# Vision tower: patch embedding, state-space scan, attention and routed experts

A Trainium2 kernel in raw Bass, and a series of changes to it. Each change is traced through the code, then its result is given.

The kernel runs eight images of 144 tokens through a state-space layer, an attention layer and eight capacity-limited experts. Each phase is a loop of eight slots built by `run_slots`, with the first and last slot peeled and the six between them in a `Fori` loop of two slots per trip. `tensor` writes matmuls into `ps`, `vector` and `scalar` evacuate and transform them, `pool` computes powers and residual sums and issues the scatters, and `sync` moves weights, rows and results. Residuals go to `ysum` through the single buffer `base`, and expert outputs are scatter-added into `ysum` from the two-slot buffer `og`. All order between engines comes from counted semaphores, with each DMA adding 16.

## The inputs

The reference program's inputs, by name, type and shape:

~~~text
x: float32 [8, 3, 96, 96]
L0_tok_w: float32 [192, 3, 8, 8]
L0_tok_b: float32 [192]
L0_attn_W_in: float32 [192, 902]
L0_attn_conv_w: float32 [512, 4]
L0_attn_conv_b: float32 [512]
L0_attn_dt_bias: float32 [6]
L0_attn_A_log: float32 [6]
L0_attn_D: float32 [6]
L0_attn_norm_w: float32 [384]
L0_attn_W_out: float32 [384, 192]
L0_ffn_ln1_w: float32 [192]
L0_ffn_ln1_b: float32 [192]
L0_ffn_ln2_w: float32 [192]
L0_ffn_ln2_b: float32 [192]
L0_ffn_attn_qkv_w: float32 [192, 576]
L0_ffn_attn_qkv_b: float32 [576]
L0_ffn_attn_proj_w: float32 [192, 192]
L0_ffn_attn_proj_b: float32 [192]
L0_ffn_w_g: float32 [192, 8]
L0_ffn_exp_fc_w: float32 [8, 192, 768]
L0_ffn_exp_fc_b: float32 [8, 1, 768]
L0_ffn_exp_proj_w: float32 [8, 768, 192]
L0_ffn_exp_proj_b: float32 [8, 1, 192]
~~~

## The kernel

This version passes the check below. Parts that the changes do not touch are left out, as marked.

~~~python
from contextlib import ExitStack
import concourse.bass as bass
from concourse import mybir
ALU = mybir.AluOpType
ACT = mybir.ActivationFunctionType
F32 = mybir.dt.float32
BF16 = mybir.dt.bfloat16
I32 = mybir.dt.int32
AX = mybir.AxisListType
IMAGES = 8
CHANNELS, SIDE, PATCH = 3, 96, 8
GRID = SIDE // PATCH
TOKENS = GRID * GRID
T = TOKENS // 2
TILES = 2 * IMAGES
D = 192
HALF = D // 2
NTOK = IMAGES * TOKENS
D_INNER = 2 * D
HEADS, HEAD = 6, 64
STATE = 64
NCH = (D_INNER + 2 * STATE) // 128
TAPS = 4
D_PROJ = 2 * D_INNER + 2 * STATE + HEADS
AHEADS, AHEAD = 12, 16
PAD = 32
GROUPS = AHEADS // 4
EXPERTS = 8
CAP = 360
CHUNK = CAP // 3
FF = 4 * D
FT = FF // 128
ROW = D + EXPERTS + 1
GATE0, TOKCOL = D, D + EXPERTS
SLOTS = EXPERTS * CAP
OUT_OF_RANGE = 8192.0
EPS = 1e-5
QMAX = 127.0
MAGIC = 12582912.0
assert CAP == int(2 * 1.25 * NTOK // EXPERTS) and CAP % 2 == 0 and NTOK == TILES * T
def tower(nc, a, out):
    with ExitStack() as ctx:
        def sb(name, shape, dt=F32):
            return ctx.enter_context(nc.sbuf_tensor(name, shape, dt))
        def over(arena, at, shape, dt=F32):
            names = "abcdef"[:len(shape) - 1]
            size = 1
            for n in shape[1:]:
                size *= n
            end = at + (size if dt == F32 else size // 2)
            view = arena[0:shape[0], at:end]
            if dt != F32:
                view = view.bitcast(dt)
            return view.rearrange(f"p ({' '.join(names)}) -> p {' '.join(names)}", **dict(zip(names, shape[1:]))), end
        def sem(name):
            return ctx.enter_context(nc.semaphore(name))
        xslots = nc.dram_tensor("xslots", [SLOTS, ROW], F32, kind="Internal").ap()
        ysum = nc.dram_tensor("ysum", [NTOK + CAP, D], F32, kind="Internal").ap()
        ps = ctx.enter_context(nc.psum_tensor("ps", [128, 8, 512], F32))
# ... lines 60 to 190 left out
        g1 = sb("g1", [T, TILES, EXPERTS])
        g2 = sb("g2", [T, TILES, EXPERTS])
        fill = sb("fill", [CHUNK, 3, ROW])
        xs = sb("xs", [CHUNK, 2, 3, ROW])
        ob = sb("ob", [CHUNK, 3, D])
        og = sb("og", [CHUNK, 2, 3, D])
        s_x = sem("s_x")
        s_w = sem("s_w")
        s_par = sem("s_par")
        s_part = sem("s_part")
        s_moeb = sem("s_moeb")
        s_fillx = sem("s_fillx")
        s_const = sem("s_const")
        s_pad = sem("s_pad")
        s_padb = sem("s_padb")
        s_prep = sem("s_prep")
        s_fcbT = sem("s_fcbT")
        s_fcb = sem("s_fcb")
        s_absmax = sem("s_absmax")
        s_absall = sem("s_absall")
        s_scale = sem("s_scale")
        s_rnd = sem("s_rnd")
        s_q = sem("s_q")
        s_qT = sem("s_qT")
        s_qTe = sem("s_qTe")
# ... lines 216 to 242 left out
        s_xsT = sem("s_xsT")
        s_cb = sem("s_cb")
        s_cbm = sem("s_cbm")
        s_dtx = sem("s_dtx")
        s_mix = sem("s_mix")
        s_y = sem("s_y")
        s_yg = sem("s_yg")
        s_ysq = sem("s_ysq")
        s_wo = sem("s_wo")
        s_msq = sem("s_msq")
        s_rms = sem("s_rms")
        s_h1 = sem("s_h1")
        s_conv_step = sem("s_conv_step")
        s_y_step = sem("s_y_step")
# ... lines 257 to 303 left out
        s_og = sem("s_og")
        s_add = sem("s_add")
        s_out = sem("s_out")
        s_rmsp = sem("s_rmsp")
# ... lines 308 to 310 left out
        s_tokcol = sem("s_tokcol")
        s_relay = sem("s_relay")
        s_ew = [sem("s_ew0"), sem("s_ew1")]
        s_ex = [sem("s_ex0"), sem("s_ex1")]
        def bc(ap, n):
            return ap.unsqueeze(len(ap.shape)).to_broadcast(list(ap.shape) + [n])
        def bc_at(ap, at, n):
            v = ap.unsqueeze(at)
            s = list(v.shape)
            s[at] = n
            return v.to_broadcast(s)
        def imgs(t, i):
            return t[:, bass.ds(i * 2, 2), :]
        def tile(t, i, j):
            return t[:, bass.ds(i * 2 + j, 1), :].rearrange("t o d -> t (o d)")
        def run_slots(eng, slot):
            slot(0, 0, True, False)
            with eng.Fori(1, IMAGES - 2, 2) as i:
                slot(i, 1, False, False)
                slot(i + 1, 0, False, False)
            slot(7, 1, False, True)
        class Chain:
            def __init__(self, eng, s, i, per):
                self.eng, self.s, self.i, self.per, self.n = eng, s, i, per, 0
            def __call__(self, ins):
                self.n += 1
                ins.then_inc(self.s, 1)
                self.eng.wait_ge(self.s, self.i * self.per + self.n)
            def close(self):
                assert self.n == self.per, (self.n, self.per)
        block = ctx.enter_context(nc.Block())
        NPAR, NPART = 6, 11
        @block.sync
        def _(sp):
            def load(dst, src, s):
                sp.dma_start(dst, src).then_inc(s, 16)
            for c in range(2):
                load(xin[:, c, 0:NTOK // 2], a["patches"][c * HALF:(c + 1) * HALF, 0:NTOK // 2], s_x)
            load(win[:], a["L0_attn_W_in"].rearrange("(c p) n -> p c n", p=HALF), s_par)
            load(cw[:], a["L0_attn_conv_w"].rearrange("(c p) k -> p c k", p=128), s_par)
            load(cb[:], a["conv_b"], s_par)
            load(dskip[:], a["d_skip"], s_par)
            load(normw[:], a["norm_w"], s_par)
            load(wout[:], a["L0_attn_W_out"].rearrange("(c p) n -> p c n", p=128), s_par)
            load(wqkv[:], a["L0_ffn_attn_qkv_w"].rearrange("(c p) n -> p c n", p=HALF), s_part)
            sp.wait_ge(s_const, 1)
            load(ysum[NTOK:NTOK + CAP, :].rearrange("(c p) d -> p c d", p=CHUNK), fill[:, :, 0:D], s_based)
            sp.wait_ge(s_padb, 1)
            for g in range(4):
                load(qkb[PAD * g:PAD * g + AHEAD, :, :], a["qk_b"][g], s_part)
            load(ln1w[:], a["ln1_w"], s_part)
            load(ln1b[:], a["ln1_b"], s_part)
            load(fcb[:], a["fc_b"], s_part)
            load(projw[:], a["L0_ffn_attn_proj_w"].rearrange("(c p) n -> p c n", p=HALF), s_part)
            load(wg[:], a["L0_ffn_w_g"].rearrange("(c p) n -> p c n", p=HALF), s_part)
            load(vb[:], a["L0_ffn_attn_qkv_b"][2 * D:3 * D].rearrange("(o d) -> o d", o=1).to_broadcast([T, D]), s_part)
            load(pjb[:], a["L0_ffn_exp_proj_b"].rearrange("e o d -> o (e d)").to_broadcast([CHUNK, EXPERTS * D]), s_moeb)
            def load_weights(e, p):
                load(fcw[:, p, :, :], a["L0_ffn_exp_fc_w"][e].rearrange("(c p) f -> p c f", p=HALF), s_ew[p])
                load(pjw[:, p, :, :], a["L0_ffn_exp_proj_w"][e].rearrange("(f p) d -> p f d", p=128), s_ew[p])
            with sp.Fori(0, IMAGES - 1, 2) as i:
                for p in range(2):
                    sp.wait_ge(s_xc, i + p + 1)
                    load(cT[:, :], xc[STATE:128, p, NCH - 1, :], s_cT)
            sp.wait_ge(s_wo, IMAGES)
            load_weights(0, 0)
            load_weights(1, 1)
            with sp.Fori(0, IMAGES - 1, 2) as i:
                for p in range(2):
                    sp.wait_ge(s_base, i + p + 1)
                    load(ysum[bass.ds((i + p) * TOKENS, TOKENS), :].rearrange("(j t) d -> t j d", t=T), base[:], s_based)
            def load_rows(e, p):
                load(xs[:, p, :, :], xslots[bass.ds(e * CAP, CAP), :].rearrange("(c p) n -> p c n", p=CHUNK), s_ex[p])
            sp.wait_ge(s_scat, 16 * 2 * TILES)
            load_rows(0, 0)
            load_rows(1, 1)
            with sp.Fori(0, EXPERTS - 3, 2) as e:
                for p in range(2):
                    sp.wait_ge(s_pj, e + p + 1)
                    fw = a["L0_ffn_exp_fc_w"][bass.ds(e + (p + 2), 1)].rearrange("o (c p) f -> p (o c) f", p=HALF)
                    pw = a["L0_ffn_exp_proj_w"][bass.ds(e + (p + 2), 1)].rearrange("o (f p) d -> p (o f) d", p=128)
                    load(fcw[:, p, :, :], fw, s_ew[p])
                    load(pjw[:, p, :, :], pw, s_ew[p])
                    sp.wait_ge(s_add, (e + p + 1) * 48)
                    load_rows(e + (p + 2), p)
            sp.wait_ge(s_add, EXPERTS * 48)
            load(out.rearrange("b t d -> (b t) d"), ysum[0:NTOK, :], s_out)
            sp.wait_ge(s_out, 16)
        @block.scalar
        def _(act):
            def load(dst, src, s):
                act.dma_start(dst, src).then_inc(s, 16)
            act_f = nc.scalar.activation
            for c in range(2):
                load(xin[:, c, NTOK // 2:], a["patches"][c * HALF:(c + 1) * HALF, NTOK // 2:], s_x)
            load(win_tok[:], a["patch_w"].rearrange("(c p) d -> p c d", p=HALF), s_w)
            for dst, name in ((tokb, "L0_tok_b"), (dtb, "L0_attn_dt_bias"), (alog, "L0_attn_A_log"),
                              (ln2w, "L0_ffn_ln2_w"), (ln2b, "L0_ffn_ln2_b"), (projb, "L0_ffn_attn_proj_b")):
                load(dst[:], a[name].rearrange("(o d) -> o d", o=1).to_broadcast(list(dst.shape)), s_w)
            act.wait_ge(s_w, 16 * 7)
            act_f(aexp[:], alog[:], ACT.Exp).then_inc(s_aexp, 1)
# ... lines 412 to 418 left out
            act.wait_ge(s_dtT, 1)
            act_f(dtT[:].rearrange("h (n t) -> h n t", n=3), ps[0:HEADS, 2:5, 0:NTOK // 3], ACT.Copy).then_inc(s_dtTe, 1)
            act.wait_ge(s_dabs, 1)
            act_f(dexp[:], dabs[:], ACT.Exp, scale=-1.0).then_inc(s_dexp, 1)
            act.wait_ge(s_donep, 1)
            act_f(dlog[:], donep[:], ACT.Ln).then_inc(s_dlog, 1)
            def square(m):
                act.wait_ge(s_yg, m + 1)
                act_f(ysq[:], yg[:], ACT.Square).then_inc(s_ysq, 1)
            def ssm_slot(i, p, first, last):
                act.wait_ge(s_proj, i * 3 + 2)
                act.wait_ge(s_conv, i)
# ... lines 431 to 434 left out
                act_f(decay[:].rearrange("s k h t -> s k (h t)"), ps[0:T, 5:8, 0:HEADS * T], ACT.Exp).then_inc(s_decay, 1)
                if not first:
                    square(i - 1)
                act.wait_ge(s_proj, i * 3 + 3)
# ... lines 439 to 444 left out
            def att_ao(m):
                act.wait_ge(s_aoT, m + 1)
                act_f(aoT[:], ps[0:HALF, 4, 0:2 * TOKENS].rearrange("k (c t) -> k c t", c=2), ACT.Copy).then_inc(s_aoTe, 1)
            def att_x2(m):
                act.wait_ge(s_x2T, m + 1)
                act_f(x2T[:], ps[0:HALF, 4, 0:2 * TOKENS].rearrange("k (c t) -> k c t", c=2), ACT.Copy).then_inc(s_x2Te, 1)
            def att_slot(i, p, first, last):
                act.wait_ge(s_xhT, i + 1)
                for c in range(2):
                    ins = act_f(xT[:, c, :], ps[0:HALF, 4, c * TOKENS:(c + 1) * TOKENS], ACT.Identity,
                                bias=ln1b[:, c:c + 1], scale=ln1w[:, c:c + 1])
                ins.then_inc(s_xT, 1)
                if not first:
                    att_ao(i - 1)
                for c in range(GROUPS):
                    act.wait_ge(s_sub, i * 3 + (c + 1))
                    act_f(probs[:, c], probs[:, c], ACT.Exp).then_inc(s_exp, 1)
                    act.wait_ge(s_pT, i * 3 + (c + 1))
                    act_f(probsT[:, c].rearrange("s (b g) k t -> s b (g k t)", b=2),
                          ps[0:T, 5:7, 0:6 * T], ACT.Copy).then_inc(s_pTe, 1)
                    if c == 0 and not first:
                        att_x2(i - 1)
            run_slots(act, att_slot)
# ... lines 468 to 470 left out
            act_f(pexp[:], pdiff[:], ACT.Exp).then_inc(s_pe, 1)
            def exp_slot(e, p, first, last):
                for f in range(FT):
                    if f == 0:
                        act.wait_ge(s_pj, e)
                    act.wait_ge(s_fc, e * FT + (f + 1))
                    act_f(hid[:, f, :], ps[:, 2 + (2 * p + f) % 4, 0:CAP], ACT.Gelu,
                          bias=fcb[:, bass.ds(e * FT + f, 1)]).then_inc(s_gelu, 1)
            run_slots(act, exp_slot)
        @block.gpsimd
        def _(pool):
# ... lines 482 to 489 left out
            g.memset(restart[:], 1.0)
            g.memset(fill[:], 0.0)
            g.memset(onesb[:], 1.0)
            g.memset(onecol[:], 1.0)
# ... lines 494 to 497 left out
            g.memset(qkb[:], 0.0).then_inc(s_padb, 1)
            pool.wait_ge(s_padb, 1)
            for m in (ident, identb):
                g.affine_select(out=m[:], in_=m[:], compare_op=ALU.not_equal, fill=1.0, base=0,
                                pattern=[[-1, 128]], channel_multiplier=1)
            g.affine_select(out=r_le_t[:], in_=r_le_t[:], compare_op=ALU.is_ge, fill=0.0, base=0,
                            pattern=[[1, T]], channel_multiplier=-1)
            g.affine_select(out=r_gt_s[:], in_=r_gt_s[:], compare_op=ALU.is_gt, fill=0.0, base=0,
                            pattern=[[-1, T]], channel_multiplier=1)
            g.affine_select(out=r_lt_t[:], in_=r_lt_t[:], compare_op=ALU.is_gt, fill=0.0, base=0,
                            pattern=[[1, T]], channel_multiplier=-1)
            g.affine_select(out=causal[:, 0:3:2, :], in_=causal[:, 0:3:2, :], compare_op=ALU.is_ge, fill=0.0,
                            base=0, pattern=[[0, 2], [1, T]], channel_multiplier=-1)
            g.affine_select(out=maskneg[:, 0:3:2, :], in_=maskneg[:, 0:3:2, :], compare_op=ALU.is_ge, fill=-1e30,
                            base=0, pattern=[[0, 2], [-1, T]], channel_multiplier=1)
            g.affine_select(out=restart[:], in_=restart[:], compare_op=ALU.not_equal, fill=0.0,
                            base=0, pattern=[[0, EXPERTS], [1, 2 * TILES]], channel_multiplier=0)
            for e in range(EXPERTS):
                g.memset(revw[:, :, e], float(EXPERTS - e))
            g.iota(fill[:, :, TOKCOL].bitcast(I32), pattern=[[CHUNK, 3]], base=NTOK, channel_multiplier=1
                   ).then_inc(s_const, 1)
            pool.wait_ge(s_const, 1)
            for e in range(EXPERTS):
                pool.dma_start(xslots[e * CAP:(e + 1) * CAP, :].rearrange("(c p) n -> p c n", p=CHUNK), fill[:]
                               ).then_inc(s_fillx, 16)
            pool.wait_ge(s_absmax, 2)
            g.partition_all_reduce(absall[0:HALF, :], absmax[0:HALF, :], HALF, bass.bass_isa.ReduceOp.absmax
                                   ).then_inc(s_absall, 1)
            pool.wait_ge(s_var, 1)
            g.tensor_tensor(rstd_all[:], veps_all[:], minus_half[:], ALU.pow).then_inc(s_rstd, 1)
            pool.wait_ge(s_par, 16 * NPAR)
            g.tensor_tensor(wout[:], wout[:], bc(normw[:], D), ALU.mult)
            pool.wait_ge(s_part, 16 * NPART)
            scale = float(AHEAD) ** -0.5
            for k in range(2):
                for c in range(2):
                    src = wqkv[:, c, k * D:(k + 1) * D].rearrange("p (h d) -> p h d", d=AHEAD)
                    g.tensor_scalar(wqk[:, c, k, :, 0:AHEAD], src, 1.0 if k else scale, None, ALU.mult)
            g.tensor_scalar(qkb[:, 0, :], qkb[:, 0, :], scale, None, ALU.mult).then_inc(s_prep, 1)
            def pow_rms(m):
                pool.wait_ge(s_msq, m + 1)
                g.tensor_tensor(rms[:], msq[:], minus_half[:, 0:2], ALU.pow).then_inc(s_rms, 1)
            pool.wait_ge(s_as, 1)
            def ssm_slot(i, p, first, last):
                pool.wait_ge(s_seg, i)
                for k in range(3):
                    ins = g.tensor_tensor(amask[:, k], bc_at(bc_at(r_le_t[:], 1, HEADS), 1, 2),
                                          bc(asplit[:, k, bass.ds(i * 2, 2), :], T), ALU.mult)
                ins.then_inc(s_amask, 1)
                if not first:
                    pow_rms(i - 1)
            run_slots(pool, ssm_slot)
            pow_rms(IMAGES - 1)
            def rstd_ln(i):
                for n in range(2):
                    pool.wait_ge(s_var1, i * 2 + (n + 1))
                    g.tensor_tensor(rstd[:], veps[:], minus_half[:, 0:2], ALU.pow).then_inc(s_rstd1, 1)
            def after_attention(m):
                pool.wait_ge(s_x1, m + 1)
                pool.wait_ge(s_based, (m + 1) * 16)
                g.tensor_tensor(base[:], x1[:], imgs(h, m), ALU.add).then_inc(s_base, 1)
                pool.wait_ge(s_var2, m + 1)
                g.tensor_tensor(rstd[:], veps[:], minus_half[:, 0:2], ALU.pow).then_inc(s_rstd2, 1)
                pool.wait_ge(s_x2, m + 1)
                g.tensor_copy(xd[:, bass.ds(m * 2, 2), 0:D], x2[:]).then_inc(s_xd, 1)
            rstd_ln(0)
            g.iota(xd[:, :, TOKCOL].bitcast(I32), pattern=[[T, TILES]], base=0, channel_multiplier=1).then_inc(s_tokcol, 1)
            def att_slot(i, p, first, last):
                if not first:
                    after_attention(i - 1)
                if not last:
                    rstd_ln(i + 1)
            run_slots(pool, att_slot)
            after_attention(IMAGES - 1)
            pool.wait_ge(s_gate, 1)
            pool.wait_ge(s_slot, 1)
            pool.wait_ge(s_xd, IMAGES)
            pool.wait_ge(s_tokcol, 1)
            pool.wait_ge(s_fillx, 16 * EXPERTS)
            for n in range(2 * TILES):
                g.indirect_dma_start(out=xslots[:, :],
                                     out_offset=bass.IndirectOffsetOnAxis(ap=slot[:, n:n + 1], axis=0),
                                     in_=xd[:, n % TILES, :], in_offset=None,
                                     bounds_check=SLOTS - 1, oob_is_err=False).then_inc(s_scat, 16)
            pool.wait_ge(s_based, 16 * (IMAGES + 1))
            def exp_slot(e, p, first, last):
                pool.wait_ge(s_relay, e)
                pool.wait_ge(s_og, e + 1)
                pool.wait_ge(s_add, e * 48)
                g.tensor_tensor(sparep[:], onecol[0:1, :], onecol[0:1, :], ALU.mult).then_inc(s_relay, 1)
                for c in range(3):
                    g.indirect_dma_start(out=ysum[:, :],
                                         out_offset=bass.IndirectOffsetOnAxis(
                                             ap=xs[:, p, c, TOKCOL:TOKCOL + 1].bitcast(I32), axis=0),
                                         in_=og[:, p, c, :], in_offset=None, compute_op=ALU.add).then_inc(s_add, 16)
            run_slots(pool, exp_slot)
        @block.vector
        def _(dve):
# ... lines 596 to 649 left out
            link(v.scalar_tensor_tensor(out=amat[:], in0=dt[:], scalar=-1.0, in1=bc_at(aexp[:], 1, TILES),
                                        op0=ALU.mult, op1=ALU.mult))
            link(v.tensor_copy(asplit[:, 0], amat[:]))
            link(v.tensor_tensor(arest[:], amat[:], asplit[:, 0], ALU.subtract))
            link(v.tensor_copy(asplit[:, 1], arest[:]))
            link(v.tensor_tensor(arest[:], arest[:], asplit[:, 1], ALU.subtract))
            v.tensor_copy(asplit[:, 2], arest[:]).then_inc(s_as, 1)
            dve.wait_ge(s_par, 16 * NPAR)
            dve.wait_ge(s_const, 1)
            def gate_y(m, q):
                step = Chain(dve, s_y_step, m, 1)
                dve.wait_ge(s_y, m + 1)
                for c in range(3):
                    ins = v.scalar_tensor_tensor(out=yg[:, c, :], in0=xc[:, q, c, :], scalar=dskip[:, c:c + 1],
                                                 in1=ps[:, 3, c * TOKENS:(c + 1) * TOKENS], op0=ALU.mult, op1=ALU.add)
                step(ins)
                v.tensor_tensor(yg[:], yg[:], sz[:, q], ALU.mult).then_inc(s_yg, 1)
            def residual(m):
                dve.wait_ge(s_wo, m + 1)
                v.tensor_scalar(msq[:], ps[0:T, 4, 400:402], 1.0 / D_INNER, EPS, ALU.mult, ALU.add).then_inc(s_msq, 1)
                dve.wait_ge(s_rms, m + 1)
                for j in range(2):
                    ins = v.scalar_tensor_tensor(out=tile(h, m, j), in0=ps[0:T, 4, j * D:(j + 1) * D],
                                                 scalar=rms[:, j:j + 1], in1=tile(h, m, j), op0=ALU.mult, op1=ALU.add)
                ins.then_inc(s_h1, 1)
            def ssm_slot(i, p, first, last):
                step = Chain(dve, s_conv_step, i, TAPS - 1)
                dve.wait_ge(s_xpad, i + 1)
# ... lines 678 to 690 left out
                ins.then_inc(s_conv, 1)
                if not first:
                    gate_y(i - 1, 1 - p)
                    residual(i - 1)
# ... lines 695 to 698 left out
                ins.then_inc(s_dtx, 1)
                dve.wait_ge(s_cb, i + 1)
                v.tensor_tensor(cbm[:], ps[0:T, 2, TOKENS:TOKENS + 3 * T].rearrange("s (k t) -> s k t", k=3),
                                causal[:], ALU.mult).then_inc(s_cbm, 1)
# ... lines 703 to 708 left out
            def normalise(step, src, dst, s_var_, s_rstd_, count):
                v.memset(spare[:], 0.0)
                v.bn_stats(stats[:, 0, :], src(0))
                step(v.bn_stats(stats[:, 1, :], src(1)))
                v.memset(spare[:], 0.0)
                v.bn_aggr(mv[:, 0, :], stats[:, 0, :])
                step(v.bn_aggr(mv[:, 1, :], stats[:, 1, :]))
                v.tensor_scalar_add(veps[:], mv[:, :, 1], EPS).then_inc(s_var_, 1)
                dve.wait_ge(s_rstd_, count)
                for j in range(2):
                    ins = v.tensor_scalar(dst(j), src(j), mv[:, j, 0:1], rstd[:, j:j + 1], ALU.subtract, ALU.mult)
                return ins
            def enter(i, p):
                step = Chain(dve, s_ln_step, i, 5)
                step(normalise(step, lambda j: tile(h, i, j), lambda j: tile(u, i, j), s_var1, s_rstd1, i * 2 + 1))
                normalise(step, lambda j: tile(u, i, j), lambda j: xh[:, p, j, :], s_var1, s_rstd1, i * 2 + 2
                          ).then_inc(s_xh, 1)
                step.close()
            def after_attention(m):
                step = Chain(dve, s_x1_step, m, 5)
                dve.wait_ge(s_pr, m + 1)
                step(v.tensor_tensor(x1[:], ps[0:T, 4, 0:2 * D].rearrange("t (j d) -> t j d", j=2),
                                     bc_at(projb[:], 1, 2), ALU.add))
                v.tensor_tensor(x1[:], x1[:], imgs(u, m), ALU.add).then_inc(s_x1, 1)
                dve.wait_ge(s_x1, m + 1)
                step(normalise(step, lambda j: x1[:, j, :], lambda j: xh2[:, j, :], s_var2, s_rstd2, m + 1))
                step(v.tensor_tensor(xh2[:], xh2[:], bc_at(ln2w[:], 1, 2), ALU.mult))
                v.tensor_tensor(x2[:], xh2[:], bc_at(ln2b[:], 1, 2), ALU.add).then_inc(s_x2, 1)
                step.close()
            def logits(m):
                dve.wait_ge(s_lgp, m + 1)
                v.tensor_copy(imgs(lg, m), ps[0:T, 4, 0:2 * EXPERTS].rearrange("t (j e) -> t j e", j=2)).then_inc(s_lg, 1)
            def att_slot(i, p, first, last):
                dve.wait_ge(s_qk, i + 1)
                for k, dst in ((0, qs), (1, ks)):
                    v.tensor_tensor(dst[:], ps[:, 5 + k, 0:GROUPS * TOKENS].rearrange("p (c t) -> p c t", c=GROUPS),
                                    bc(qkb[:, k, :], TOKENS), ALU.add)
                dve.wait_ge(s_v, i + 1)
                v.tensor_tensor(vaug[:, :, :, 0:AHEAD],
                                ps[0:T, 7, 0:2 * D].rearrange("t (j h d) -> t j h d", j=2, d=AHEAD),
                                bc_at(vb[:], 1, 2).rearrange("t j (h d) -> t j h d", d=AHEAD), ALU.add).then_inc(s_qkv, 1)
                step = Chain(dve, s_max_step, i, GROUPS)
                for c in range(GROUPS):
                    dve.wait_ge(s_s, i * 3 + (c + 1))
                    v.tensor_reduce(smax[:, :, 0], ps[0:T, 0:4, 0:T], AX.X, ALU.max)
                    step(v.tensor_reduce(smax[:, :, 1], ps[0:T, 0:4, T:3 * T], AX.X, ALU.max))
                    v.tensor_tensor(probs[:, c, :, 0, :], ps[0:T, 0:4, 0:T], bc(smax[:, :, 0], T), ALU.subtract)
                    v.tensor_tensor(probs[:, c, :, 1:3, :].rearrange("t g k s -> t g (k s)"), ps[0:T, 0:4, T:3 * T],
                                    bc(smax[:, :, 1], 2 * T), ALU.subtract).then_inc(s_sub, 1)
                    if c == 0 and not first:
                        after_attention(i - 1)
                step.close()
                if not first:
                    logits(i - 1)
                if not last:
                    enter(i + 1, 1 - p)
                dve.wait_ge(s_pv, i + 1)
                step = Chain(dve, s_ao_step, i, 1)
                pv = ps[0:T, 7, 0:2 * AHEADS * (AHEAD + 1)].rearrange("t (n e) -> t n e", e=AHEAD + 1)
                step(v.reciprocal(rden[:], pv[:, :, AHEAD]))
                v.tensor_tensor(ao[:].rearrange("t j (h d) -> t (j h) d", d=AHEAD), pv[:, :, 0:AHEAD],
                                bc(rden[:], AHEAD), ALU.mult).then_inc(s_ao, 1)
            dve.wait_ge(s_prep, 1)
            dve.wait_ge(s_part, 16 * NPART)
            dve.wait_ge(s_h1, IMAGES)
            enter(0, 0)
            run_slots(dve, att_slot)
            after_attention(IMAGES - 1)
            logits(IMAGES - 1)
            link = Chain(dve, s_r_step, 0, 99)
            dve.wait_ge(s_lg, IMAGES)
            src = lg
            for k in range(2):
# ... lines 782 to 801 left out
            link(v.tensor_reduce(rank[:], rankm[:], AX.X, ALU.add))
            v.tensor_scalar(late[:], rank[:], float(CAP), OUT_OF_RANGE, ALU.is_ge, ALU.mult)
            link(v.scalar_tensor_tensor(out=slotf[:], in0=pick[:].rearrange("t k j -> t (k j)"), scalar=-float(CAP),
                                        in1=rank[:], op0=ALU.mult, op1=ALU.add))
            link(v.scalar_tensor_tensor(out=slotf[:], in0=slotf[:], scalar=float(EXPERTS * CAP), in1=late[:],
                                        op0=ALU.add, op1=ALU.add))
            v.tensor_copy(slot[:], slotf[:]).then_inc(s_slot, 1)
# ... lines 809 to 815 left out
            def rows_out(e, p):
                dve.wait_ge(s_et, e + 1)
                for c in range(2):
                    ins = v.tensor_copy(xsT[:, p, c, :], ps[0:HALF, c, 0:CAP])
                ins.then_inc(s_ete, 1)
            rows_out(0, 0)
            dve.wait_ge(s_moeb, 16)
            def exp_slot(e, p, first, last):
                if not last:
                    rows_out(e + 1, 1 - p)
                dve.wait_ge(s_og, e)
                dve.wait_ge(s_pj, e + 1)
                bias = pjb[:, bass.ds(e * D, D)]
                v.tensor_tensor(ob[:, 0:2, :], ps[0:CHUNK, 6, 0:2 * D].rearrange("s (c d) -> s c d", c=2),
                                bc_at(bias, 1, 2), ALU.add)
                v.tensor_tensor(ob[:, 2, :], ps[0:CHUNK, 7, 0:D], bias, ALU.add).then_inc(s_ob, 1)
                dve.wait_ge(s_ob, e + 1)
                dve.wait_ge(s_relay, e)
                for c in range(3):
                    ins = v.tensor_scalar(og[:, p, c, :], ob[:, c, :], xs[:, p, c, bass.ds(e + GATE0, 1)], None, ALU.mult)
                ins.then_inc(s_og, 1)
            run_slots(dve, exp_slot)
        @block.tensor
        def _(pe):
            mm, tr = nc.tensor.matmul, nc.tensor.transpose
            pe.wait_ge(s_const, 1)
            pe.wait_ge(s_q, 1)
            for b in range(IMAGES):
                if b >= 2:
                    pe.wait_ge(s_h, b - 1)
# ... lines 846 to 861 left out
            pe.wait_ge(s_hnTe, IMAGES)
            n3 = NTOK // 3
            for n in range(3):
                for c in range(2):
                    ins = mm(ps[0:HEADS, 2 + n, 0:n3], win[:, c, D_PROJ - HEADS:D_PROJ], hnT[:, c, n * n3:(n + 1) * n3],
                             start=c == 0, stop=c == 1)
            ins.then_inc(s_dtT, 1)
            pe.wait_ge(s_dtTe, 1)
            for j in range(TILES):
                ins = tr(ps[0:T, 5, j * HEADS:(j + 1) * HEADS], dtT[:, j * T:(j + 1) * T], ident[0:HEADS, 0:HEADS])
            ins.then_inc(s_dtp, 1)
            pe.wait_ge(s_as, 1)
            def scan_out(m, q):
                pe.wait_ge(s_mix, m + 1)
                for hd in range(HEADS):
                    r = slice(64 * (hd % 2), 64 * (hd % 2) + 64)
                    at = (hd // 2) * TOKENS
                    mm(ps[r, 3, at:at + TOKENS], dtx[:, q, 0, hd, :], mix[:, q, 0:2, hd, :], start=True, stop=False)
                    ins = mm(ps[r, 3, at + T:at + TOKENS], dtx[:, q, 1, hd, :], mix[:, q, 2, hd, :], start=False, stop=True)
                ins.then_inc(s_y, 1)
                pe.wait_ge(s_yg, m + 1)
                for j in range(2):
                    for c in range(3):
                        mm(ps[0:T, 4, j * D:(j + 1) * D], yg[:, c, j * T:(j + 1) * T], wout[:, c, :],
                           start=c == 0, stop=c == 2)
                pe.wait_ge(s_ysq, m + 1)
                for j in range(2):
                    for c in range(3):
                        ins = mm(ps[0:T, 4, 400 + j:401 + j], ysq[:, c, j * T:(j + 1) * T], onecol[:, :],
                                 start=c == 0, stop=c == 2)
                ins.then_inc(s_wo, 1)
            def ssm_slot(i, p, first, last):
                pe.wait_ge(s_dtx, i)
                pe.wait_ge(s_cbm, i)
                def project(bank, n, c0):
                    for c in range(n):
                        w = (c0 + c) * 128
                        for k in range(2):
                            ins = mm(ps[:, bank, c * TOKENS:(c + 1) * TOKENS], win[:, k, w:w + 128],
                                     hnT[:, k, bass.ds(i * TOKENS, TOKENS)], start=k == 0, stop=k == 1)
                    ins.then_inc(s_proj, 1)
# ... lines 903 to 916 left out
                ins.then_inc(s_seg, 1)
                if not first:
                    scan_out(i - 1, 1 - p)
                pe.wait_ge(s_xc, i + 1)
# ... lines 921 to 927 left out
                mm(ps[0:T, 2, 2 * TOKENS:2 * TOKENS + T], xc[0:STATE, p, 3, T:TOKENS], cT[:, T:TOKENS],
                   start=True, stop=True).then_inc(s_cb, 1)
            run_slots(pe, ssm_slot)
            scan_out(IMAGES - 1, 1)
            pe.wait_ge(s_prep, 1)
            pe.wait_ge(s_part, 16 * NPART)
            pe.wait_ge(s_h1, IMAGES)
            def att_out_T(m):
                pe.wait_ge(s_ao, m + 1)
                for c in range(2):
                    for j in range(2):
                        at = c * TOKENS + j * T
                        ins = tr(ps[0:HALF, 4, at:at + T], ao[:, j, c * HALF:(c + 1) * HALF], ident[0:T, 0:T])
                ins.then_inc(s_aoT, 1)
            def att_project(m):
                pe.wait_ge(s_aoTe, m + 1)
                for j in range(2):
                    for c in range(2):
                        ins = mm(ps[0:T, 4, j * D:(j + 1) * D], aoT[:, c, j * T:(j + 1) * T], projw[:, c, :],
                                 start=c == 0, stop=c == 1)
                ins.then_inc(s_pr, 1)
            def router_T(m):
                pe.wait_ge(s_x2, m + 1)
                for c in range(2):
                    for j in range(2):
                        at = c * TOKENS + j * T
                        ins = tr(ps[0:HALF, 4, at:at + T], x2[:, j, c * HALF:(c + 1) * HALF], ident[0:T, 0:T])
                ins.then_inc(s_x2T, 1)
            def router(m):
                pe.wait_ge(s_x2Te, m + 1)
                for j in range(2):
                    for c in range(2):
                        ins = mm(ps[0:T, 4, j * EXPERTS:(j + 1) * EXPERTS], x2T[:, c, j * T:(j + 1) * T], wg[:, c, :],
                                 start=c == 0, stop=c == 1)
                ins.then_inc(s_lgp, 1)
            def att_slot(i, p, first, last):
                pe.wait_ge(s_xh, i + 1)
                for c in range(2):
                    for j in range(2):
                        at = c * TOKENS + j * T
                        ins = tr(ps[0:HALF, 4, at:at + T], xh[:, p, j, c * HALF:(c + 1) * HALF], ident[0:T, 0:T])
                ins.then_inc(s_xhT, 1)
                pe.wait_ge(s_xT, i + 1)
                if not first:
                    att_out_T(i - 1)
                    pe.wait_ge(s_pTe, i * 3)
                for k in range(2):
                    for c in range(GROUPS):
                        for f in range(2):
                            w = wqk[:, f, k, 4 * c:4 * c + 4, :].rearrange("p h d -> p (h d)")
# ... lines 978 to 983 left out
                ins.then_inc(s_v, 1)
                if not first:
                    att_project(i - 1)
                def scores(c):
                    pe.wait_ge(s_sub, i * 3 + c)
                    for g in range(4):
                        mm(ps[0:T, g, 0:3 * T], identb[0:T, 0:T], maskneg[:].rearrange("t k s -> t (k s)"),
                           start=True, stop=False)
                    for g in range(4):
                        r = slice(PAD * g, PAD * g + PAD)
                        mm(ps[0:T, g, 0:T], qs[r, c, 0:T], ks[r, c, 0:T], start=False, stop=False)
                        ins = mm(ps[0:T, g, T:3 * T], qs[r, c, T:TOKENS], ks[r, c, :], start=False, stop=True)
                    ins.then_inc(s_s, 1)
# ... lines 997 to 1018 left out
                weigh(0)
                if not first:
                    router_T(i - 1)
                scores(2)
                weigh(1)
                if not first:
                    router(i - 1)
                weigh(2)
            run_slots(pe, att_slot)
            att_out_T_wait = IMAGES - 1
            pe.wait_ge(s_lg, IMAGES - 1)
            att_out_T(att_out_T_wait)
            att_project(IMAGES - 1)
# ... lines 1032 to 1037 left out
            def rows_in(e, p, n):
                pe.wait_ge(s_ex[p], n * 16)
                for c in range(2):
                    for k in range(3):
                        ins = tr(ps[0:HALF, c, k * CHUNK:(k + 1) * CHUNK], xs[:, p, k, c * HALF:(c + 1) * HALF],
                                 ident[0:CHUNK, 0:CHUNK])
                ins.then_inc(s_et, 1)
            pe.wait_ge(s_slot, 1)
            rows_in(0, 0, 1)
            def exp_slot(e, p, first, last):
                half = 1 if first else 4 if last else None
                n = half if half else (e + (1 if p else 2)) // 2
                pe.wait_ge(s_ew[p], n * 32)
                pe.wait_ge(s_ete, e + 1)
                for f in range(FT):
                    if not first or f > 3:
                        pe.wait_ge(s_gelu, e * FT + (f - 3))
                    for c in range(2):
                        ins = mm(ps[:, 2 + (2 * p + f) % 4, 0:CAP], fcw[:, p, c, f * 128:(f + 1) * 128], xsT[:, p, c, :],
                                 start=c == 0, stop=c == 1)
                    ins.then_inc(s_fc, 1)
                if not last:
                    rows_in(e + 1, 1 - p, 1 if first else (e + (3 if p else 2)) // 2)
                pe.wait_ge(s_gelu, e * FT + FT)
                pe.wait_ge(s_ob, e)
                for k in range(3):
                    for f in range(FT):
                        ins = mm(ps[0:CHUNK, 6 + k // 2, (k % 2) * D:(k % 2) * D + D],
                                 hid[:, f, k * CHUNK:(k + 1) * CHUNK], pjw[:, p, f, :], start=f == 0, stop=f == FT - 1)
                ins.then_inc(s_pj, 1)
# ... lines 1068 to 1082 left out
_INS = ["x", "L0_tok_w", "L0_tok_b", "L0_attn_W_in", "L0_attn_conv_w", "L0_attn_conv_b", "L0_attn_dt_bias",
# ... lines 1084 to 1087 left out
_OUTS = [((IMAGES, TOKENS, D), "float32")]
def kernel(**inputs):
# ... lines 1090 to 1095 left out
    for name, x in _layouts({n: inputs[n] for n in _INS}).items():
        x = _np.ascontiguousarray(x)
        arrays[f"in_{name}_dram"] = x
        aps[name] = nc.dram_tensor(f"in_{name}_dram", x.shape, _mybir.dt.from_np(x.dtype), kind="ExternalInput").ap()
    shape, dtype = _OUTS[0]
    out = nc.dram_tensor("out_0_dram", shape, _mybir.dt.from_np(_np.dtype(dtype)), kind="ExternalOutput").ap()
# ... lines 1102 to 1105 left out
~~~

## The check

Each version is built for the chip and then run in the instruction-level simulator with its race detector on. The run must end, and the outputs must be finite and agree with the reference within bounds. A version can fail by a data race (a PSUM bank conflict among them), a semaphore race, a deadlock, NaN or inf, wrong values, a read of memory that it has not written, or a refusal by the build. The simulator fills memory that was never written with NaN and refuses most reads of bytes that still belong to an earlier tile.

## Change 1, to the kernel above

~~~diff
--- before.py
+++ after.py
@@ -200,6 +200,7 @@
         s_part = sem("s_part")
         s_moeb = sem("s_moeb")
         s_fillx = sem("s_fillx")
+        s_filly = sem("s_filly")
         s_const = sem("s_const")
         s_pad = sem("s_pad")
         s_padb = sem("s_padb")
@@ -353,8 +354,6 @@
             load(normw[:], a["norm_w"], s_par)
             load(wout[:], a["L0_attn_W_out"].rearrange("(c p) n -> p c n", p=128), s_par)
             load(wqkv[:], a["L0_ffn_attn_qkv_w"].rearrange("(c p) n -> p c n", p=HALF), s_part)
-            sp.wait_ge(s_const, 1)
-            load(ysum[NTOK:NTOK + CAP, :].rearrange("(c p) d -> p c d", p=CHUNK), fill[:, :, 0:D], s_based)
             sp.wait_ge(s_padb, 1)
             for g in range(4):
                 load(qkb[PAD * g:PAD * g + AHEAD, :, :], a["qk_b"][g], s_part)
@@ -371,6 +370,7 @@
             with sp.Fori(0, IMAGES - 1, 2) as i:
                 for p in range(2):
                     sp.wait_ge(s_xc, i + p + 1)
+                    sp.wait_ge(s_cb, i + p)
                     load(cT[:, :], xc[STATE:128, p, NCH - 1, :], s_cT)
             sp.wait_ge(s_wo, IMAGES)
             load_weights(0, 0)
@@ -520,6 +520,8 @@
             for e in range(EXPERTS):
                 pool.dma_start(xslots[e * CAP:(e + 1) * CAP, :].rearrange("(c p) n -> p c n", p=CHUNK), fill[:]
                                ).then_inc(s_fillx, 16)
+            pool.dma_start(ysum[NTOK:NTOK + CAP, :].rearrange("(c p) d -> p c d", p=CHUNK), fill[:, :, 0:D]
+                           ).then_inc(s_filly, 16)
             pool.wait_ge(s_absmax, 2)
             g.partition_all_reduce(absall[0:HALF, :], absmax[0:HALF, :], HALF, bass.bass_isa.ReduceOp.absmax
                                    ).then_inc(s_absall, 1)
@@ -554,7 +556,7 @@
                     g.tensor_tensor(rstd[:], veps[:], minus_half[:, 0:2], ALU.pow).then_inc(s_rstd1, 1)
             def after_attention(m):
                 pool.wait_ge(s_x1, m + 1)
-                pool.wait_ge(s_based, (m + 1) * 16)
+                pool.wait_ge(s_based, m * 16)
                 g.tensor_tensor(base[:], x1[:], imgs(h, m), ALU.add).then_inc(s_base, 1)
                 pool.wait_ge(s_var2, m + 1)
                 g.tensor_tensor(rstd[:], veps[:], minus_half[:, 0:2], ALU.pow).then_inc(s_rstd2, 1)
@@ -579,7 +581,8 @@
                                      out_offset=bass.IndirectOffsetOnAxis(ap=slot[:, n:n + 1], axis=0),
                                      in_=xd[:, n % TILES, :], in_offset=None,
                                      bounds_check=SLOTS - 1, oob_is_err=False).then_inc(s_scat, 16)
-            pool.wait_ge(s_based, 16 * (IMAGES + 1))
+            pool.wait_ge(s_based, 16 * IMAGES)
+            pool.wait_ge(s_filly, 16)
             def exp_slot(e, p, first, last):
                 pool.wait_ge(s_relay, e)
                 pool.wait_ge(s_og, e + 1)
@@ -659,6 +662,7 @@
             def gate_y(m, q):
                 step = Chain(dve, s_y_step, m, 1)
                 dve.wait_ge(s_y, m + 1)
+                dve.wait_ge(s_wo, m)
                 for c in range(3):
                     ins = v.scalar_tensor_tensor(out=yg[:, c, :], in0=xc[:, q, c, :], scalar=dskip[:, c:c + 1],
                                                  in1=ps[:, 3, c * TOKENS:(c + 1) * TOKENS], op0=ALU.mult, op1=ALU.add)
@@ -727,11 +731,13 @@
             def after_attention(m):
                 step = Chain(dve, s_x1_step, m, 5)
                 dve.wait_ge(s_pr, m + 1)
+                dve.wait_ge(s_base, m)
                 step(v.tensor_tensor(x1[:], ps[0:T, 4, 0:2 * D].rearrange("t (j d) -> t j d", j=2),
                                      bc_at(projb[:], 1, 2), ALU.add))
                 v.tensor_tensor(x1[:], x1[:], imgs(u, m), ALU.add).then_inc(s_x1, 1)
                 dve.wait_ge(s_x1, m + 1)
                 step(normalise(step, lambda j: x1[:, j, :], lambda j: xh2[:, j, :], s_var2, s_rstd2, m + 1))
+                dve.wait_ge(s_xd, m)
                 step(v.tensor_tensor(xh2[:], xh2[:], bc_at(ln2w[:], 1, 2), ALU.mult))
                 v.tensor_tensor(x2[:], xh2[:], bc_at(ln2b[:], 1, 2), ALU.add).then_inc(s_x2, 1)
                 step.close()
@@ -830,7 +836,8 @@
                                 bc_at(bias, 1, 2), ALU.add)
                 v.tensor_tensor(ob[:, 2, :], ps[0:CHUNK, 7, 0:D], bias, ALU.add).then_inc(s_ob, 1)
                 dve.wait_ge(s_ob, e + 1)
-                dve.wait_ge(s_relay, e)
+                if not first:
+                    dve.wait_ge(s_add, (e - 1) * 48)
                 for c in range(3):
                     ins = v.tensor_scalar(og[:, p, c, :], ob[:, c, :], xs[:, p, c, bass.ds(e + GATE0, 1)], None, ALU.mult)
                 ins.then_inc(s_og, 1)
@@ -873,6 +880,7 @@
             pe.wait_ge(s_as, 1)
             def scan_out(m, q):
                 pe.wait_ge(s_mix, m + 1)
+                pe.wait_ge(s_yg, m)
                 for hd in range(HEADS):
                     r = slice(64 * (hd % 2), 64 * (hd % 2) + 64)
                     at = (hd // 2) * TOKENS
@@ -880,6 +888,7 @@
                     ins = mm(ps[r, 3, at + T:at + TOKENS], dtx[:, q, 1, hd, :], mix[:, q, 2, hd, :], start=False, stop=True)
                 ins.then_inc(s_y, 1)
                 pe.wait_ge(s_yg, m + 1)
+                pe.wait_ge(s_h1, m)
                 for j in range(2):
                     for c in range(3):
                         mm(ps[0:T, 4, j * D:(j + 1) * D], yg[:, c, j * T:(j + 1) * T], wout[:, c, :],
@@ -962,6 +971,8 @@
                 ins.then_inc(s_lgp, 1)
             def att_slot(i, p, first, last):
                 pe.wait_ge(s_xh, i + 1)
+                if not first:
+                    pe.wait_ge(s_lg, i - 1)
                 for c in range(2):
                     for j in range(2):
                         at = c * TOKENS + j * T
~~~

The change moves the `ysum` tail fill to the `pool` queue under `s_filly`, rebases the `s_based` counts, replaces one `s_relay` wait with `s_add`, and adds waits on several engines. Two things are to be checked: whether `m * 16` on `s_based` means the preceding store has finished reading `base`, and whether `(e - 1) * 48` on `s_add` means the scatter-adds have finished reading `og[:, p]`.

`s_based` now receives 16 from each of the eight `base` stores and from nothing else. Store m needs `s_base` at m + 1, and `pool` gives that increment only after its own wait for `m * 16`. At that wait at most m stores can have been issued, so `m * 16` means all m have landed and their reads of `base` are over. Image 0 waits for 0 and has no earlier reader. Before the scatter-adds, `16 * IMAGES` = 128 covers the eight stores and `s_filly` at 16 covers the tail.

Expert e writes `og[:, p]`, last read by expert e - 2. Experts 0 to e - 2 add (e - 1) * 3 * 16 = `(e - 1) * 48`. `pool` issues expert e - 1's scatters only once `s_add` has that value, so their increments cannot stand in for it. For e = 1 the count is 0 and the slot is unused.

The other added waits name earlier images. For example, `logits(i - 2)` precedes the `enter` that raises `s_xh` to i + 1, already awaited by `pe` before `s_lg`. No circle forms.

Verdict: it passes the check.

Result: the version passed the check.

## Change 2, on top of change 1

~~~diff
--- before.py
+++ after.py
@@ -556,7 +556,7 @@
                     g.tensor_tensor(rstd[:], veps[:], minus_half[:, 0:2], ALU.pow).then_inc(s_rstd1, 1)
             def after_attention(m):
                 pool.wait_ge(s_x1, m + 1)
-                pool.wait_ge(s_based, m * 16)
+                pool.wait_ge(s_based, (m + 1) * 16)
                 g.tensor_tensor(base[:], x1[:], imgs(h, m), ALU.add).then_inc(s_base, 1)
                 pool.wait_ge(s_var2, m + 1)
                 g.tensor_tensor(rstd[:], veps[:], minus_half[:, 0:2], ALU.pow).then_inc(s_rstd2, 1)
~~~

The change raises the `s_based` threshold in `after_attention` on `pool` from `m * 16` to `(m + 1) * 16`, leaving the `ysum` tail fill on `s_filly`. Two things are to be checked: whether `s_based` can reach that threshold before `pool` increments `s_base` for image `m`, and whether the wait of `16 * IMAGES` before `exp_slot` is reached with every `base` store counted.

In the version it starts from, the tail fill counts on `s_filly`, so `s_based` is incremented only by the eight stores of `base[:]` on `sp`. The store of image m sits behind `sp.wait_ge(s_base, i + p + 1)`, which needs `s_base` at m + 1. The instruction that raises `s_base` is `g.tensor_tensor(base[:], x1[:], imgs(h, m), ALU.add).then_inc(s_base, 1)`, and it follows the changed wait.

Take m = 0, reached by `pool` in attention slot 1. `s_based` is 0 and must be 16. The first 16 comes from image 0's store. `sp` holds that store until `s_base` is 1, while `s_base` is 0. The only increment that makes it 1 stands behind `pool`'s own wait. `pool` waits for `sp` and `sp` waits for `pool`, with both counts at 0.

The wait of `16 * IMAGES` asks for 128, which is exactly eight stores of 16, so its count matches the stores. `pool` meets it later in its program and never gets there. The run deadlocks at image 0.

Verdict: it deadlocks.

Result: the version deadlocked.

~~~text
DeadlockException: Deadlock detected!
simulate(): machine quiescent with 16 timeline(s) still parked — deadlock:
  Core 0: PL waits for SP, SP waits for PL.
  The program has branches, so an instruction said to be still to come may never run.
  Core 0: PL is stuck at I-3365 (FusedRegOps, just before kernel.py:560): s_based (Sem181) is 0 and must be >= 16. SP I-109 (DMACopy, kernel.py:347) would add 16, but comes 1 instruction after I-3333, where SP is stuck; 1 more instruction would add to it.
  Core 0: SP is stuck at I-3333 (FusedRegOps, just before kernel.py:347): s_base (Sem180) is 0 and mu
~~~

## Change 3, to the kernel above

~~~diff
--- before.py
+++ after.py
@@ -353,8 +353,6 @@
             load(normw[:], a["norm_w"], s_par)
             load(wout[:], a["L0_attn_W_out"].rearrange("(c p) n -> p c n", p=128), s_par)
             load(wqkv[:], a["L0_ffn_attn_qkv_w"].rearrange("(c p) n -> p c n", p=HALF), s_part)
-            sp.wait_ge(s_const, 1)
-            load(ysum[NTOK:NTOK + CAP, :].rearrange("(c p) d -> p c d", p=CHUNK), fill[:, :, 0:D], s_based)
             sp.wait_ge(s_padb, 1)
             for g in range(4):
                 load(qkb[PAD * g:PAD * g + AHEAD, :, :], a["qk_b"][g], s_part)
@@ -371,6 +369,7 @@
             with sp.Fori(0, IMAGES - 1, 2) as i:
                 for p in range(2):
                     sp.wait_ge(s_xc, i + p + 1)
+                    sp.wait_ge(s_cb, i + p)
                     load(cT[:, :], xc[STATE:128, p, NCH - 1, :], s_cT)
             sp.wait_ge(s_wo, IMAGES)
             load_weights(0, 0)
~~~

The change removes the `s_const` wait and the `ysum` tail store from the `sync` block, and adds an `s_cb` wait before each load of `cT`. Two things are to be checked: whether `s_cb` can reach `i + p` without depending on the `cT` load that waits for it, and whether the remaining increments of `s_based` can satisfy every wait on `pool`.

`s_cb` rises by one per image, on the last printed matmul of the state-space slot, which reads `cT[:, T:TOKENS]`. The load for image n = i + p now waits for `s_cb` at n, so it waits for the matmuls of images 0 to n - 1. Their `cT` loads were issued earlier in the same loop, and image 0 waits for 0. The new wait closes no circle; it keeps `cT` until its reader is done.

`s_based` loses its first 16 with the tail store. Only the eight `base[:]` stores still raise it, while `after_attention` on `pool` keeps `pool.wait_ge(s_based, (m + 1) * 16)`. At m = 0, `pool` needs 16 and finds 0. The first store that could add 16 is held on `sp` until `s_base` is 1. `s_base` is raised by the `base[:]` addition that follows `pool`'s wait, so it stays 0. `pool` waits for `sp`, and `sp` waits for `pool`.

The wait of 144 before `exp_slot` is also out of reach, since eight stores give 128, but `pool` stops at image 0 first. The run deadlocks.

Verdict: it deadlocks.

Result: the version deadlocked.

~~~text
DeadlockException: Deadlock detected!
simulate(): machine quiescent with 16 timeline(s) still parked — deadlock:
  Core 0: PL waits for SP, SP waits for PL.
  The program has branches, so an instruction said to be still to come may never run.
  Core 0: PL is stuck at I-3331 (FusedRegOps, just before kernel.py:557): s_based (Sem180) is 0 and must be >= 16. SP I-109 (DMACopy, kernel.py:346) would add 16, but comes 1 instruction after I-3299, where SP is stuck; 1 more instruction would add to it.
  Core 0: SP is stuck at I-3299 (FusedRegOps, just before kernel.py:346): s_base (Sem179) is 0 and mu
~~~
